# A change to a kernel

A Trainium2 kernel in raw Bass. Each change is traced through the code before it is run; then its result is given, and at the end why.

## The inputs

From the reference program:

~~~python
kernel_name = 'mk_early_fusion_embed_d2_tok_img1024_r4_cbd2b0'
~~~

The reference program's inputs, by name, type and shape:

~~~text
x: float32 [4, 3, 224, 224]
x_txt: int32 [4, 512]
mask_BS_i1_0: int32 [4, 512]
L0_tok_weight: float32 [256, 768]
L0_tok_class_token: float32 [1, 1, 256]
L0_tok_pos_embedding: float32 [1, 1, 256]
L0_txt_emb: float32 [28, 256]
L0_txt_pca_lookup: float32 [28, 20]
L0_txt_proj_w: float32 [20, 256]
L0_txt_proj_b: float32 [256]
L0_txt_fus_w: float32 [512, 256]
L0_txt_fus_b: float32 [256]
L0_txt_ln_g: float32 [256]
L0_txt_ln_b: float32 [256]
L0_attn_Wqkv: float32 [256, 768]
L0_attn_Wproj: float32 [256, 256]
L0_attn_lambda_q1: float32 [128]
L0_attn_lambda_k1: float32 [128]
L0_attn_lambda_q2: float32 [128]
L0_attn_lambda_k2: float32 [128]
L0_ffn_w_gate: float32 [1024, 256]
L0_ffn_w_up: float32 [1024, 256]
L0_ffn_w_down: float32 [256, 1024]
L1_attn_Wq: float32 [16, 256, 64]
L1_attn_bq: float32 [16, 64]
L1_attn_Wk: float32 [16, 256, 64]
L1_attn_bk: float32 [16, 64]
L1_attn_Wv: float32 [16, 256, 64]
L1_attn_bv: float32 [16, 64]
L1_attn_Wc: float32 [1024, 256]
L1_attn_bc: float32 [256]
L1_ffn_norm1_w: float32 [256]
L1_ffn_w1: float32 [1024, 256]
L1_ffn_act_scale: float32 [1]
L1_ffn_act_bias: float32 [1]
L1_ffn_norm2_w: float32 [1024]
L1_ffn_w2: float32 [256, 1024]
~~~

## The kernel

This version passes the check below. Parts that the changes do not touch are left out, as marked.

~~~python
from contextlib import ExitStack
import concourse.bass as bass
from concourse import mybir
F32 = mybir.dt.float32
BF16 = mybir.dt.bfloat16
I32 = mybir.dt.int32
ALU = mybir.AluOpType
ACT = mybir.ActivationFunctionType
AX = mybir.AxisListType
P = 128
B = 4
IMG = 224
PATCH = 16
NSIDE = IMG // PATCH
NPATCH = NSIDE * NSIDE
HALF = NPATCH // 2
TXT = 512
VOC = 28
T = 1 + NPATCH + TXT
NT = -(-T // P)
TP = NT * P
TAIL = T - (NT - 1) * P
TILES = B * NT
D = 256
DC = D // P
FF = 1024
FC = FF // P
MAGIC = 12582912.0
QEPS = 1e-5
LNEPS = 1e-5
FEAT = PATCH * PATCH * 3
class Kernel:
    def __init__(self, nc, args, out, ctx):
# ... lines 34 to 37 left out
        self.identf = self.sb(ctx, "identf", [P, P], F32)
        self.onesf = self.sb(ctx, "onesf", [P, P], F32)
# ... lines 40 to 45 left out
        self.w2T = self.sb(ctx, "w2T", [P, FC, D], BF16)
        self.tokT = self.sb(ctx, "tokT", [P, PATCH, D], BF16)
# ... lines 48 to 54 stand in the diff
        self.ys = dram("y_scratch", [B * TP, D])
    def sb(self, ctx, name, shape, dt):
        return ctx.enter_context(self.nc.sbuf_tensor(self.stage + name, shape, dt))
    def ps(self, ctx, name, shape, dt):
        return ctx.enter_context(self.nc.psum_tensor(self.stage + name, shape, dt))
    def sem(self, ctx, name):
        made = ctx.enter_context(self.nc.semaphore(self.stage + name))
        self.sems.append(made.num)
        return made
    def clear_semaphores(self):
        low, high = min(self.sems), max(self.sems) + 1
        assert len(set(self.sems)) == high - low
        with self.nc.Block() as block:
            @block.gpsimd
            def _(pool):
                pool.sem_clear(range(low, high))
WEIGHTS = ["L0_tok_weight", "L0_ffn_w_gate", "L0_ffn_w_up", "L0_ffn_w_down", "L1_ffn_w1", "L1_ffn_w2"]
TOK, GATE, UP, DOWN, W1, W2 = range(6)
# ... lines 73 to 76 left out
        sb = lambda n, s, t: k.sb(ctx, n, s, t)
# ... lines 78 to 83 left out
        scale = sb("scale", [P, 6], F32)
# ... lines 85 to 96 left out
        s_tr = k.sem(ctx, "transposed")
# ... lines 98 to 184 left out
def stage_embed(k):
    nc, a = k.nc, k.a
    COLS = 2 * NPATCH * PATCH
    TK = 2 * NPATCH
    k.stage = "embed_"
    with ExitStack() as ctx:
        sb = lambda n, s, t: k.sb(ctx, n, s, t)
        ps = lambda n, s, t=F32: k.ps(ctx, n, s, t)
        sem = lambda n: k.sem(ctx, n)
        x = sb("x", [P, COLS], F32)
        y = sb("y", [P, COLS], F32)
        xq = sb("xq", [P, COLS], BF16)
        mx = sb("mx", [P, TK], F32)
        ss = sb("ss", [P, TK], F32)
        tk = sb("tk", [P, 8, 8], F32)
        mxT, ssT, root, rr, mxn, dq, inv, sT = [tk[0:HALF, i, :] for i in range(8)]
# ... lines 201 to 203 left out
        clsp = sb("clsp", [1, D], F32)
        emb_out = sb("emb_out", [P, 8, D], F32)
        zero = sb("zero", [P, D], F32)
# ... lines 207 to 212 left out
        lng = sb("lng", [P, D], F32)
        lnb = sb("lnb", [P, D], F32)
        embT = sb("embT", [P, DC, VOC], F32)
        projT = sb("projT", [P, DC, 20], F32)
# ... lines 217 to 223 stand in the diff
        io_f = sb("io_f", [VOC, 1], F32)
# ... lines 225 to 237 stand in the diff
        ps_o = ps("ps_o", [P, 2, 512])
        ps_a = ps("ps_a", [P, 512])
        ps_b = ps("ps_b", [P, 2, 512])
        s_x = sem("x_loaded")
# ... lines 242 to 244 left out
        s_sq = sem("squared")
# ... lines 246 to 248 left out
        s_root = sem("root")
        s_bc = sem("scales_spread")
# ... lines 251 to 253 left out
        s_eo = sem("embed_out")
# ... lines 255 to 257 left out
        s_tx = sem("text_step")
        s_trt = sem("tables_step_pe")
        s_tbl = sem("tables_step")
        s_oh = sem("windows_ready")
        s_fp = sem("fused_pe")
        s_fu = sem("fused_ready")
# ... lines 264 to 272 stand in the diff
            def _(sp):
                sp.wait_ge(s_pad, 2)
                for b in range(B):
                    for ch in range(3):
                        dst = x[64 * (b // 2) + 16 * ch:64 * (b // 2) + 16 * ch + 16, :]
                        dst = dst.rearrange("p (j hh c) -> p j hh c", j=2, hh=NSIDE)[:, b % 2]
# ... lines 279 to 307 stand in the diff
                              a["x_txt"].rearrange("b t -> (b t)").rearrange("(a n) -> a n", a=1).to_broadcast([VOC, B * TXT])).then_inc(s_ids, 16)
                act.dma_start(msk_i[:, :, :].rearrange("p b t -> p (b t)"),
                              a["mask_BS_i1_0"].rearrange("b t -> (b t)").rearrange("(a n) -> a n", a=1).to_broadcast([VOC, B * TXT])).then_inc(s_ids, 16)
# ... lines 311 to 316 left out
                act.dma_start(lng[:, :], a["L0_txt_ln_g"].rearrange("(a n) -> a n", a=1).to_broadcast([P, D])).then_inc(s_tw, 16)
# ... lines 318 to 329 stand in the diff
                act.activation(sd, mv[:, :, 1], ACT.Sqrt, bias=k.epsc[:, 0:1]).then_inc(s_sd, 1)
            @block.vector
            def _(dve):
# ... lines 333 to 347 left out
                dve.wait_ge(s_trt, 1)
                dve.tensor_copy(embT[:, :, :], ps_a[:, 0:DC * VOC].rearrange("p (c v) -> p c v", c=DC)).then_inc(s_tbl, 1)
                dve.tensor_copy(projT[:, :, :], ps_a[:, 64:64 + DC * 20].rearrange("p (c v) -> p c v", c=DC)).then_inc(s_tbl, 1)
                dve.tensor_copy(pcaT[:, :], ps_a[0:20, 128:128 + VOC]).then_inc(s_tbl, 1)
# ... lines 352 to 362 stand in the diff
                dve.wait_ge(s_sq, 1)
                dve.tensor_reduce(ss[:, :], y[:, :].rearrange("p (t c) -> p t c", c=PATCH), AX.X, ALU.add).then_inc(s_red, 1)
                dve.wait_ge(s_trm, 1)
                rows = lambda m: m[0:HALF, :, :].rearrange("p t (b r) -> p b t r", b=2)[:, :, :, 0:48]
# ... lines 367 to 378 left out
                dve.tensor_tensor(sT, inv, rr, ALU.mult).then_inc(s_tk, 1)
                dve.wait_ge(s_bc, 1)
                dve.tensor_tensor(y[:, :].rearrange("p (t c) -> p t c", c=PATCH), x[:, :].rearrange("p (t c) -> p t c", c=PATCH),
# ... lines 382 to 410 stand in the diff
                for c in range(DC):
                    pe.transpose(ps_a[:, c * VOC:(c + 1) * VOC], emb[:, c * P:(c + 1) * P], k.identf[0:VOC, 0:VOC])
                    pe.transpose(ps_a[:, 64 + c * 20:64 + (c + 1) * 20], projw[:, c * P:(c + 1) * P], k.identf[0:20, 0:20])
                pe.transpose(ps_a[0:20, 128:128 + VOC], pca[:, :], k.identf[0:VOC, 0:VOC]).then_inc(s_trt, 1)
                pe.wait_ge(s_tbl, 3)
                for c in range(DC):
                    pe.matmul(ps_b[0:20, 0, 0:D], projT[:, c, :], fus[:, 2 + c, :], start=(c == 0), stop=(c == DC - 1))
                for c in range(DC):
                    pe.matmul(ps_b[0:VOC, 1, 0:D], embT[:, c, :], fus[:, c, :], start=(c == 0), stop=False)
# ... lines 420 to 427 stand in the diff
                        last = pe.transpose(dst[0:HALF, t, :], src[:, HALF * t:HALF * (t + 1)], k.identf[:, :])
                last.then_inc(s_trm, 1)
                pe.wait_ge(s_tk, 8)
                for t in range(8):
                    base, c0 = 64 * (t // 4), HALF * (t % 4)
                    last = pe.matmul(ps_bc[base:base + 64, c0:c0 + HALF], tk[0:HALF, 7, t:t + 1].to_broadcast([HALF, 64]),
# ... lines 434 to 439 stand in the diff
                        pe.wait_ge(s_eo, t - 1)
                    v = xq[base:base + 48, :].rearrange("p (t c) -> p t c", c=PATCH)
                    for px in range(PATCH):
# ... lines 443 to 463 stand in the diff
    with ExitStack() as ctx:
        sb = lambda n, s, t=F32: k.sb(ctx, n, s, t)
        sem = lambda n: k.sem(ctx, n)
        wqkv = sb("wqkv", [P, DC, 768])
        st6, mv, sd, rstd = sb("st6", [P, TILES, 6]), sb("mv", [P, TILES, 2]), sb("sd", [P, TILES]), sb("rstd", [P, TILES])
        xn, xT, o = sb("xn", [P, 2, D]), sb("xT", [P, 2, D]), sb("o", [P, 2, 768])
# ... lines 470 to 472 left out
        s_w, s_st, s_bn, s_sd, s_rs = sem("w_loaded"), sem("stats"), sem("bn"), sem("sd"), sem("rstd")
        s_xn, s_tr, s_xT, s_mm, s_oq, s_okv = sem("normed"), sem("transposed"), sem("xT_ready"), sem("projected"), sem("q_out"), sem("kv_out")
        s_dma = [sem(f"stored{i}") for i in range(2)]
        with nc.Block() as block:
            @block.sync
            def _(sp):
                sp.dma_start(wqkv[:, :, :], a["L0_attn_Wqkv"].rearrange("(c p) n -> p c n", p=P)).then_inc(s_w, 16)
                with sp.Fori(0, TILES // 2) as i:
                    for s in range(2):
# ... lines 482 to 484 left out
                        sp.dma_start(k.qs[rows, :], o[:, s, 0:512]).then_inc(s_dma[s], 16)
                        sp.dma_start(k.ks[rows, :], o[:, s, 512:640]).then_inc(s_dma[s], 16)
                        sp.dma_start(k.vs[rows, :], o[:, s, 640:768]).then_inc(s_dma[s], 16)
                for s in range(2):
# ... lines 489 to 498 stand in the diff
                    for s in range(2):
                        dve.wait_ge(s_tr, 2 * i + s + 1)
                        dve.tensor_scalar(xn[:, s, :], k.h[:, bass.ds(2 * i + s + 2, 1), :], mv[:, bass.ds(2 * i + s + 2, 1), 0:1],
                                          rstd[:, bass.ds(2 * i + s + 2, 1)], ALU.subtract, ALU.mult).then_inc(s_xn, 1)
# ... lines 503 to 505 left out
                for s in range(2):
                    dve.wait_ge(s_mm, TILES - 2 + s + 1)
                    dve.wait_ge(s_dma[s], 48 * (TILES // 2 - 1))
# ... lines 509 to 516 stand in the diff
                act.activation(xT[:, 1, :], ps_x[:, 1, 0:D], ACT.Copy).then_inc(s_xT, 1)
# ... lines 518 to 529 left out
            def _(pe):
# ... lines 531 to 555 left out
HD = 16
# ... lines 557 to 566 left out
PIECES = sorted(((j, q, n, B_AT[u] + c) for u, t in enumerate(B_TILES) for j, q, n, c in t), key=lambda x: (x[1] >= 512, x[0]))
# ... lines 568 to 582 left out
        sb = lambda n, s, t=F32: k.sb(ctx, n, s, t)
        sem = lambda n: k.sem(ctx, n)
# ... lines 585 to 599 left out
        zero = sb("zero", [P, 1])
# ... lines 601 to 934 left out
        sb = lambda n, s, t=F32: k.sb(ctx, n, s, t)
        sem = lambda n: k.sem(ctx, n)
# ... lines 937 to 939 left out
        zero = sb("zero", [P, D])
# ... lines 941 to 944 left out
        s_T, s_aT, s_Y, s_yT, s_st = sem("turned"), sem("aT_ready"), sem("projected"), sem("yT_ready"), [sem(f"y_stored{i}") for i in range(2)]
        s_z = [sem(f"z_loaded{i}") for i in range(4)]
        s_zt, s_zT, s_mm, s_h = sem("z_turned"), sem("zT_ready"), sem("z_projected"), sem("h_added")
# ... lines 948 to 1039 left out
def stage_ffn(k, second):
    nc, a = k.nc, k.a
    k.stage = "ffn1_" if second else "ffn0_"
    with ExitStack() as ctx:
        sb = lambda n, s, t=F32: k.sb(ctx, n, s, t)
# ... lines 1045 to 1051 stand in the diff
        sg = sb("sg", [P, 2, 512])
        hm = sb("hm", [P, 2, FF])
# ... lines 1054 to 1058 left out
        uc = sb("uc", [P, 4])
        cG = sb("cG", [P, 2])
        upT, downT, U1, U2 = (None, k.w2T, W1, W2) if second else (k.upT, k.downT, GATE, DOWN)
        firstT = k.w1T if second else k.gateT
        if second:
            n1, n2, sab = sb("n1", [P, D]), sb("n2", [P, FF]), sb("sab", [P, 2])
            sq, v0 = sb("sq", [P, FF]), sb("v0", [P, 2, FF])
# ... lines 1066 to 1070 left out
        s_st, s_bn, s_sd, s_sm = sem("stats"), sem("bn"), sem("sd"), sem("token_step")
        s_xh, s_ss, s_xr, s_xq = sem("normed"), sem("squares"), sem("rounded"), sem("xq_ready")
# ... lines 1073 to 1078 stand in the diff
        def turns(eng, turn):
            for t in range(4):
# ... lines 1081 to 1086 left out
        with nc.Block() as block:
            @block.sync
            def _(sp):
                if second:
                    row = lambda n: a[n].rearrange("(a n) -> a n", a=1)
                    sp.dma_start(n1[:, :], row("L1_ffn_norm1_w").to_broadcast([P, D])).then_inc(s_ld, 16)
                    sp.dma_start(n2[:, :], row("L1_ffn_norm2_w").to_broadcast([P, FF])).then_inc(s_ld, 16)
                    sp.dma_start(sab[:, 0:1], row("L1_ffn_act_scale").to_broadcast([P, 1])).then_inc(s_ld, 16)
                    sp.dma_start(sab[:, 1:2], row("L1_ffn_act_bias").to_broadcast([P, 1])).then_inc(s_ld, 16)
# ... lines 1096 to 1137 stand in the diff
                        if second:
                            dve.wait_ge(s_sg, 2 * t + half + 1)
                            dve.wait_ge(s_sq, t - 1) if not isinstance(t, int) or t >= 2 else None
# ... lines 1141 to 1149 left out
                def units(t, s):
                    tt = bass.ds(t, 1)
                    c = lambda j: col[:, s, j:j + 1]
                    dve.wait_ge(s_hm, 2 * t + 2)
                    dve.tensor_reduce(c(0), hm[:, s, :], AX.X, ALU.max, apply_absolute_value=True).then_inc(s_am, 1)
                    if second:
                        dve.wait_ge(s_rt, t + 1)
# ... lines 1157 to 1164 stand in the diff
                    dve.reciprocal(c(2), c(1)).then_inc(s_sc, 1)
                    dve.tensor_scalar(co[:, tt], c(1), uc[:, 0:1], None, ALU.mult).then_inc(s_sc, 1)
                    dve.wait_ge(s_sc, 4 * t + 3)
                    dve.tensor_scalar(c(6), c(2), factor, 127.0, ALU.mult, ALU.mult).then_inc(s_sc, 1)
# ... lines 1169 to 1172 left out
                def accumulate(t, s):
                    tt = bass.ds(t, 1)
# ... lines 1175 to 1177 left out
                def turn(t, s):
# ... lines 1179 to 1183 left out
                    if live(t) or t >= 3:
                        accumulate(t - 3, 1 - s)
# ... lines 1186 to 1201 stand in the diff
                    act.wait_ge(s_G, 2 * t - 2) if not isinstance(t, int) or t >= 2 else None
                    act.activation(xT[:, s, :], psX[:, 0:D], ACT.Copy).then_inc(s_xT, 1)
                    act.activation(cG[:, s:s + 1], cA[:, bass.ds(t, 1)], ACT.Copy).then_inc(s_cG, 1)
# ... lines 1205 to 1225 left out
                x_out(0, 0)
                def turn(t, s):
                    if live(t) or t < TILES:
# ... lines 1229 to 1244 stand in the diff
                    pe.wait_ge(s_xq, t + 1)
                    pe.wait_ge(s_xT, t)
                    for c in range(DC):
                        last = pe.transpose(psX[:, c * P:(c + 1) * P], xq[:, bass.ds(t, 1), c * P:(c + 1) * P].rearrange("p a n -> p (a n)"), k.ident[:, :])
                    last.then_inc(s_xt, 1)
# ... lines 1250 to 1274 left out
                    last.then_inc(s_D, 1)
                turn_x(0, 0)
# ... lines 1277 to 1286 stand in the diff
def stage_ffn0(k):
    stage_ffn(k, False)
def stage_ffn1(k):
    stage_ffn(k, True)
PAIRS = 8
# ... lines 1292 to 1294 left out
K_AT = [sum(KW[:j]) for j in range(NT)]
# ... lines 1296 to 1301 left out
def stage_attn1(k):
    nc, a = k.nc, k.a
    k.stage = "attn1_"
    with ExitStack() as ctx:
        sb = lambda n, s, t=F32: k.sb(ctx, n, s, t)
# ... lines 1307 to 1313 stand in the diff
        bq, bk = sb("bq", [P, PAIRS]), sb("bk", [P, PAIRS])
        bv, bc = sb("bv", [P, 16 * DK]), sb("bc", [P, D])
        q = sb("q", [P, 2, T])
        kz = sb("kz", [P, 2, 2, T])
# ... lines 1318 to 1322 left out
        psS = k.ps(ctx, "psS", [P, 4 * 512], F32)
        psO = k.ps(ctx, "psO", [P, 1024], F32)
# ... lines 1325 to 1330 stand in the diff
        s_q, s_k, s_v, s_qo, s_ko, s_vo = sem("q_made"), sem("k_made"), sem("v_made"), sem("q_out"), sem("k_out"), sem("v_out")
        s_S, s_max, s_exp, s_rcp, s_vp = sem("scores"), sem("maxima"), sem("exps"), sem("recips"), sem("vp_ready")
        s_pv, s_hT, s_W, s_h = sem("pv"), sem("hT_ready"), sem("out_projected"), sem("h_added")
# ... lines 1334 to 1346 left out
        with nc.Block() as block:
            @block.sync
            def _(sp):
# ... lines 1350 to 1364 left out
                with sp.Fori(1, NP // 2) as i:
                    for s in range(2):
                        sp.wait_ge(s_k, 2 * i + (s - 1))
                        load((2 * i + s) % PAIRS, s)
            @block.gpsimd
            def _(pool):
# ... lines 1371 to 1385 stand in the diff
                        pool.wait_ge(s_v, it + 1)
# ... lines 1387 to 1394 left out
                    if not isinstance(it, int) or 0 <= it < NP - 2:
                        copy_x(it + 2, s)
# ... lines 1397 to 1408 stand in the diff
                        if has(it, "S"):
# ... lines 1410 to 1412 left out
                            act.activation(e[0:rows, s, hh, K_AT[j]:K_AT[j] + KW[j]], psS[0:rows, 512 * S_BANK[u]:512 * S_BANK[u] + KW[j]], ACT.Exp,
                                           bias=negm[0:rows, s, u:u + 1], accum_out=sums[0:rows, s, u:u + 1]).then_inc(s_exp, 1)
                        if u == 11 and has(it, "V"):
                            act.wait_ge(s_pv, it)
                            act.activation(hT[:, 1 - s, 0:T], psO[:, 0:T], ACT.Copy).then_inc(s_hT, 1)
                act.wait_ge(s_init, 2)
# ... lines 1419 to 1436 stand in the diff
                    o = 1 - s
                    for what in ORDER:
# ... lines 1439 to 1461 left out
                        elif what[0] == "W":
                            half = int(what[1])
                            c0, n = ((0, 4), (4, 2))[half]
                            dst = k.h[:, bass.ds((it - 2) // PAIRS * NT + c0, n), :]
                            dve.wait_ge(s_W, 2 * (it - 2) + half + 1)
                            if half == 0:
                                dve.wait_ge(s_h, 2 * (it - 1))
                            dve.tensor_tensor(dst, dst, psP[:, 0:n * D].rearrange("p (c n) -> p c n", n=D), ALU.add).then_inc(s_h, 1)
# ... lines 1470 to 1489 stand in the diff
                    rows, w = K_ROWS[j], KW[j]
# ... lines 1491 to 1577 left out
        s_out = k.sem(ctx, "stored")
# ... lines 1579 to 1613 left out
~~~

## The check

Each version is built for the chip and then run in the instruction-level simulator with its race detector on. The run must end, and the outputs must be finite and agree with the reference within bounds. A version can fail by a data race, a semaphore race, a deadlock, NaN or inf, wrong values, a read of memory that it has not written, or a refusal by the build. The simulator fills memory that was never written with NaN and refuses most reads of bytes that still belong to an earlier tile. The race detector takes semaphore waits and drains, with what follows from them, as order. Queue order serves between TensorE's matmuls and transposes, except in the row-tile case below; on another engine it does not order a compute instruction's write after an earlier compute instruction's read, whatever the distance. It also counts as data races, when nothing orders them, two engines on one PSUM bank and 32-partition quadrant, reads included; two matmuls from different row tiles of one tiling mode into one bank and quadrant; and two Pool instructions in which different Q7 cores both read or both write the same 16 partitions, the cores being counted from each operand's start partition. A wait on an engine's compute instruction covers its earlier compute instructions. Most reads of SBUF or PSUM bytes last written under another tensor's name are refused, padding included.

## Change 1, to the kernel above

~~~diff
--- before.py
+++ after.py
@@ -48,7 +48,6 @@
         self.unit = self.sb(ctx, "unit", [P, 6], F32)
         self.epsc = self.sb(ctx, "epsc", [P, 3], F32)
         dram = lambda n, s, t=F32: nc.dram_tensor(n, s, t, kind="Internal").ap()
-        self.h0 = dram("h0_scratch", [B, TP, D])
         self.qs = dram("q_scratch", [B * TP, 512])
         self.ks = dram("k_scratch", [B * TP, 128])
         self.vs = dram("v_scratch", [B * TP, 128])
@@ -217,7 +216,7 @@
         pcaT = sb("pcaT", [20, VOC], F32)
         pp = sb("pp", [20, D], F32)
         tab1 = sb("tab1", [VOC, D], F32)
-        tab2 = sb("tab2", [VOC, D + 1], F32)
+        tab2 = sb("tab2", [VOC, D], F32)
         ids_i = sb("ids_i", [VOC, B, TXT], I32)
         msk_i = sb("msk_i", [VOC, B, TXT], I32)
         io_i = sb("io_i", [VOC, 1], I32)
@@ -225,13 +224,14 @@
         spare = k.att[0:VOC, :, :].rearrange("p t n -> p (t n)").rearrange("p (i b t) -> p i b t", i=3, b=B)
         ids, oh, mk = [spare[:, i, :, :] for i in range(3)]
         moh = sb("moh", [VOC, B, TXT + 2], F32)
-        win = sb("win", [VOC, B, TXT], F32)
+        win = ids
         NX = B * TXT // P
-        ln = sb("ln", [P, 8, NX], F32)
+        TB = TXT // P
+        ln = sb("ln", [P, 4, NX], F32)
         lens, rlen, sd, rstd = [ln[:, i, :] for i in range(4)]
         st6 = sb("st6", [P, NX, 6], F32)
         mv = sb("mv", [P, NX, 2], F32)
-        fused = k.h[:, 0:NX, :]
+        fused = sb("fused", [P, NX, D], F32)
         ps_mx = ps("ps_mx", [P, 4, P])
         ps_ss = ps("ps_ss", [P, 4, P])
         ps_bc = ps("ps_bc", [P, TK])
@@ -264,9 +264,10 @@
         s_st = sem("stats_step")
         s_sd = sem("sd_ready")
         s_nrm = sem("normed")
-        s_gm = sem("gained")
+        s_len = sem("window_lengths")
+        s_bn = sem("bn")
+        s_own = sem("own_part")
         s_bt = sem("biased")
-        s_out = sem("h0_written")
         s_h = sem("h_loaded")
         with nc.Block() as block:
             @block.sync
@@ -279,29 +280,29 @@
                         sp.dma_start(dst, a["x"][b, ch].rearrange("(hh py) c -> py hh c", py=PATCH)).then_inc(s_x, 16)
                 sp.dma_start(pos[:, :], a["L0_tok_pos_embedding"][0].to_broadcast([P, D])).then_inc(s_tw, 16)
                 sp.dma_start(cls[:, :], a["L0_tok_class_token"][0]).then_inc(s_tw, 16)
+                for b in range(B):
+                    sp.wait_ge(s_bt, TB * (b + 1))
+                    first = (1 + NPATCH) // P
+                    cut = P - (1 + NPATCH) % P
+                    text = fused[:, TB * b:TB * (b + 1), :]
+                    h_b = k.h[:, NT * b:NT * (b + 1), :]
+                    sp.dma_start(h_b[P - cut:P, first:first + TB, :], text[0:cut, :, :]).then_inc(s_h, 16)
+                    sp.dma_start(h_b[0:P - cut, first + 1:first + 1 + TB, :], text[cut:P, :, :]).then_inc(s_h, 16)
                 for t in range(8):
                     sp.wait_ge(s_eo, t + 1)
-                    b, half = t // 2, t % 2
-                    sp.dma_start(k.h0[b, 1 + half * HALF:1 + (half + 1) * HALF, :], emb_out[0:HALF, t, :]).then_inc(s_out, 16)
-                for b in range(B):
-                    sp.wait_ge(s_bt, 4 * b + 4)
-                    sp.dma_start(k.h0[b, 1 + NPATCH:T, :].rearrange("(c p) n -> p c n", p=P),
-                                 fused[:, 4 * b:4 * b + 4, :]).then_inc(s_out, 16)
-                sp.wait_ge(s_out, 16 * (8 + 4 + 8))
-                for b in range(B):
-                    sp.dma_start(k.h[:, NT * b:NT * (b + 1), :], k.h0[b].rearrange("(c p) n -> p c n", p=P)).then_inc(s_h, 16)
-                sp.wait_ge(s_h, 16 * B)
+                    first, row = t // 2 * NT, 1 + t % 2 * HALF
+                    for n in range(2):
+                        r0, r1 = (row, min(row + HALF, P)) if n == 0 else (P, row + HALF)
+                        if r0 < r1:
+                            at = r0 % P
+                            sp.dma_start(k.h[at:at + r1 - r0, first + r0 // P, :], emb_out[r0 - row:r1 - row, t, :]).then_inc(s_h, 16)
+                sp.wait_ge(s_h, 16 * (2 * B + B + 2 * B + 2 * B))
             @block.gpsimd
             def _(pool):
                 pool.iota(io_i[:, :], pattern=[[0, 1]], base=0, channel_multiplier=1).then_inc(s_io, 1)
                 pool.memset(zero[:, :], 0.0).then_inc(s_zero, 1)
                 pool.memset(moh[:, :, 0:1], 0.0).then_inc(s_io, 1)
                 pool.memset(moh[:, :, TXT + 1:TXT + 2], 0.0).then_inc(s_io, 1)
-                for t in range(NX):
-                    pool.wait_ge(s_nrm, t + 1)
-                    pool.tensor_tensor(fused[:, t, :], fused[:, t, :], lng[:, :], ALU.mult).then_inc(s_gm, 1)
-                    pool.wait_ge(s_gm, t + 1)
-                    pool.tensor_tensor(fused[:, t, :], fused[:, t, :], lnb[:, :], ALU.add).then_inc(s_bt, 1)
             @block.scalar
             def _(act):
                 act.dma_start(ids_i[:, :, :].rearrange("p b t -> p (b t)"),
@@ -318,12 +319,16 @@
                 act.dma_start(lnb[:, :], a["L0_txt_ln_b"].rearrange("(a n) -> a n", a=1).to_broadcast([P, D])).then_inc(s_tw, 16)
                 act.wait_ge(s_zero, 1)
                 for b in range(B):
-                    act.dma_start(k.h0[b, T:TP, :], zero[0:TP - T, :]).then_inc(s_out, 16)
+                    act.dma_start(k.h[TAIL:P, NT * (b + 1) - 1, :], zero[0:TP - T, :]).then_inc(s_h, 16)
                 act.wait_ge(s_cls, 1)
                 for b in range(B):
-                    act.dma_start(k.h0[b, 0:1, :], clsp[:, :]).then_inc(s_out, 16)
-                act.wait_ge(s_x, 16 * 12)
-                act.activation(y[:, :], x[:, :], ACT.Square).then_inc(s_sq, 1)
+                    act.dma_start(k.h[0:1, NT * b, :], clsp[:, :]).then_inc(s_h, 16)
+                for t in range(NX):
+                    if t == 4:
+                        act.wait_ge(s_x, 16 * 12)
+                        act.activation(y[:, :], x[:, :], ACT.Square).then_inc(s_sq, 1)
+                    act.wait_ge(s_fp, t + 1)
+                    act.activation(fused[:, t, :], ps_o[:, t % 2, 0:D], ACT.Copy).then_inc(s_own, 1)
                 act.wait_ge(s_tk, 1)
                 act.activation(root, ssT, ACT.Sqrt, bias=k.epsc[0:HALF, 1:2], scale=1.0 / FEAT).then_inc(s_root, 1)
                 act.wait_ge(s_st, NX)
@@ -352,11 +357,24 @@
                 dve.wait_ge(s_trt, 2)
                 dve.tensor_copy(pp[:, :], ps_b[0:20, 0, 0:D]).then_inc(s_tbl, 1)
                 dve.tensor_copy(tab1[:, :], ps_b[0:VOC, 1, 0:D]).then_inc(s_tbl, 1)
-                dve.memset(tab2[:, D:D + 1], 1.0).then_inc(s_tbl, 1)
                 dve.wait_ge(s_trt, 3)
-                dve.tensor_copy(tab2[:, 0:D], ps_a[0:VOC, 0:D]).then_inc(s_tbl, 1)
+                dve.tensor_copy(tab2[:, :], ps_a[0:VOC, 0:D]).then_inc(s_tbl, 1)
                 dve.wait_ge(s_tw, 16 * 10)
                 dve.tensor_tensor(clsp[:, :], cls[:, :], pos[0:1, :], ALU.add).then_inc(s_cls, 1)
+                dve.wait_ge(s_len, 1)
+                dve.tensor_scalar(lens, ps_mx[:, 0, 0:NX], 1.0, None, ALU.max).then_inc(s_fu, 1)
+                dve.wait_ge(s_fu, 1)
+                dve.reciprocal(rlen, lens).then_inc(s_fu, 1)
+                dve.wait_ge(s_fu, 2)
+                for t in range(NX):
+                    dve.wait_ge(s_own, t + 1)
+                    dve.scalar_tensor_tensor(out=fused[:, t, :], in0=ps_b[:, t % 2, 0:D], scalar=rlen[:, t:t + 1],
+                                             in1=fused[:, t, :], op0=ALU.mult, op1=ALU.add).then_inc(s_fu, 1)
+                    dve.wait_ge(s_fu, 3 + t)
+                    dve.bn_stats(st6[:, t, :], fused[:, t, :]).then_inc(s_bn, 1)
+                dve.wait_ge(s_bn, NX)
+                for t in range(NX):
+                    dve.bn_aggr(mv[:, t, :], st6[:, t, :]).then_inc(s_st, 1)
                 dve.wait_ge(s_x, 16 * 12)
                 dve.tensor_reduce(mx[:, :], x[:, :].rearrange("p (t c) -> p t c", c=PATCH), AX.X, ALU.max,
                                   apply_absolute_value=True).then_inc(s_red, 1)
@@ -382,29 +400,21 @@
                                   ps_bc[:, :].unsqueeze(2).to_broadcast([P, TK, PATCH]), ALU.mult).then_inc(s_y, 1)
                 dve.wait_ge(s_y, 1)
                 dve.tensor_scalar(xq[:, :], y[:, :], MAGIC, -MAGIC, ALU.add, ALU.add).then_inc(s_q, 1)
+                dve.wait_ge(s_sd, 1)
+                dve.reciprocal(rstd, sd).then_inc(s_st, 1)
+                dve.wait_ge(s_st, NX + 1)
+                def normed(t):
+                    dve.scalar_tensor_tensor(out=fused[:, t, :], in0=fused[:, t, :], scalar=mv[:, t, 0:1], in1=lng[:, :],
+                                             op0=ALU.subtract, op1=ALU.mult).then_inc(s_nrm, 1)
+                    dve.wait_ge(s_nrm, t + 1)
+                    dve.scalar_tensor_tensor(out=fused[:, t, :], in0=fused[:, t, :], scalar=rstd[:, t:t + 1], in1=lnb[:, :],
+                                             op0=ALU.mult, op1=ALU.add).then_inc(s_bt, 1)
                 for t in range(8):
+                    for n in range(NX // 8):
+                        normed(t * (NX // 8) + n)
                     dve.wait_ge(s_mm, t + 1)
                     dve.scalar_tensor_tensor(out=emb_out[0:HALF, t, :], in0=ps_o[0:HALF, t % 2, 0:D], scalar=dqw[0:HALF, t:t + 1],
                                              in1=pos[0:HALF, :], op0=ALU.mult, op1=ALU.add).then_inc(s_eo, 1)
-                for t in range(NX):
-                    dve.wait_ge(s_fp, t + 1)
-                    dve.tensor_scalar(lens[:, t:t + 1], ps_b[:, t % 2, D:D + 1], 1.0, None, ALU.max).then_inc(s_fu, 1)
-                    dve.wait_ge(s_fu, 4 * t + 1)
-                    dve.reciprocal(rlen[:, t:t + 1], lens[:, t:t + 1]).then_inc(s_fu, 1)
-                    dve.wait_ge(s_fu, 4 * t + 2)
-                    dve.tensor_scalar(fused[:, t, :], ps_b[:, t % 2, 0:D], rlen[:, t:t + 1], None, ALU.mult).then_inc(s_fu, 1)
-                    dve.wait_ge(s_fu, 4 * t + 3)
-                    dve.tensor_tensor(fused[:, t, :], fused[:, t, :], ps_o[:, t % 2, 0:D], ALU.add).then_inc(s_fu, 1)
-                    dve.wait_ge(s_fu, 4 * t + 4)
-                    dve.bn_stats(st6[:, t, :], fused[:, t, :]).then_inc(s_tx, 1)
-                    dve.wait_ge(s_tx, 7 + t)
-                    dve.bn_aggr(mv[:, t, :], st6[:, t, :]).then_inc(s_st, 1)
-                dve.wait_ge(s_sd, 1)
-                dve.reciprocal(rstd, sd).then_inc(s_st, 1)
-                dve.wait_ge(s_st, NX + 1)
-                for t in range(NX):
-                    dve.tensor_scalar(fused[:, t, :], fused[:, t, :], mv[:, t, 0:1], rstd[:, t:t + 1],
-                                      ALU.subtract, ALU.mult).then_inc(s_nrm, 1)
             @block.tensor
             def _(pe):
                 pe.wait_ge(s_tw, 16 * 10)
@@ -420,8 +430,19 @@
                 for c in range(DC):
                     pe.matmul(ps_b[0:VOC, 1, 0:D], projb[:, c:c + 1].to_broadcast([P, VOC]), fus[:, 2 + c, :], start=False, stop=False)
                 pe.matmul(ps_b[0:VOC, 1, 0:D], k.onesf[0:1, 0:VOC], fusb[:, :], start=False, stop=True).then_inc(s_trt, 1)
+                pe.wait_ge(s_tbl, 5)
+                pe.matmul(ps_a[0:VOC, 0:D], pcaT[:, :], pp[:, :], start=True, stop=True).then_inc(s_trt, 1)
+                pe.wait_ge(s_oh, 1)
+                for t in range(NX):
+                    last = pe.matmul(ps_mx[:, 0, t:t + 1], win[:, t // TB, P * (t % TB):P * (t % TB + 1)], k.onesf[0:VOC, 0:1], start=True, stop=True)
+                last.then_inc(s_len, 1)
                 pe.wait_ge(s_tbl, 6)
-                pe.matmul(ps_a[0:VOC, 0:D], pcaT[:, :], pp[:, :], start=True, stop=True).then_inc(s_trt, 1)
+                for t in range(NX):
+                    b, c0 = t // TB, P * (t % TB)
+                    if t >= 2:
+                        pe.wait_ge(s_fu, 2 + t - 1)
+                    pe.matmul(ps_o[:, t % 2, 0:D], oh[:, b, c0:c0 + P], tab1[:, :], start=True, stop=True)
+                    pe.matmul(ps_b[:, t % 2, 0:D], win[:, b, c0:c0 + P], tab2[:, :], start=True, stop=True).then_inc(s_fp, 1)
                 pe.wait_ge(s_red, 2)
                 for t in range(4):
                     for src, dst in ((mx, ps_mx), (ss, ps_ss)):
@@ -434,6 +455,7 @@
                                      k.identf[0:HALF, 0:HALF], start=True, stop=True)
                 last.then_inc(s_bc, 1)
                 pe.wait_ge(s_q, 1)
+                pe.wait_ge(s_fu, 2 + NX)
                 for t in range(8):
                     base, c0 = 64 * (t // 4), HALF * (t % 4)
                     if t >= 2:
@@ -443,21 +465,23 @@
                         last = pe.matmul(ps_o[0:HALF, t % 2, 0:D], v[:, c0:c0 + HALF, px], k.tokT[base:base + 48, px, :],
                                          start=(px == 0), stop=(px == PATCH - 1))
                     last.then_inc(s_mm, 1)
-                pe.wait_ge(s_eo, 8)
-                pe.wait_ge(s_oh, 1)
-                pe.wait_ge(s_tbl, 7)
-                for t in range(NX):
-                    b, c0 = t // 4, P * (t % 4)
-                    if t >= 2:
-                        pe.wait_ge(s_fu, 4 * (t - 1))
-                    pe.matmul(ps_o[:, t % 2, 0:D], oh[:, b, c0:c0 + P], tab1[:, :], start=True, stop=True)
-                    pe.matmul(ps_b[:, t % 2, 0:D + 1], win[:, b, c0:c0 + P], tab2[:, :], start=True, stop=True).then_inc(s_fp, 1)
-def norm_stats(dve, k, st6, mv, s_st, s_bn):
-    for t in range(TILES):
+def batch_tiles(b):
+    return range(b * NT, (b + 1) * NT) if b >= 0 else []
+def norm_stats(dve, k, b, st6, mv, s_st, s_bn):
+    for t in batch_tiles(b):
         dve.bn_stats(st6[:, t, :], k.h[:, t, :]).then_inc(s_bn, 1)
-    dve.wait_ge(s_bn, TILES)
-    for t in range(TILES):
+    dve.wait_ge(s_bn, (b + 1) * NT)
+    for t in batch_tiles(b):
         dve.bn_aggr(mv[:, t, :], st6[:, t, :]).then_inc(s_st, 1)
+def norm_root(act, k, b, mv, sd, s_st, s_sd):
+    act.wait_ge(s_st, (b + 1) * NT)
+    ts = slice(b * NT, (b + 1) * NT)
+    act.activation(sd[:, ts], mv[:, ts, 1], ACT.Sqrt, bias=k.epsc[:, 0:1]).then_inc(s_sd, 1)
+def norm_recip(dve, b, sd, rstd, s_sd, s_rs):
+    dve.wait_ge(s_sd, b + 1)
+    ts = slice(b * NT, (b + 1) * NT)
+    dve.reciprocal(rstd[:, ts], sd[:, ts]).then_inc(s_rs, 1)
+    dve.wait_ge(s_rs, b + 1)
 def stage_qkv(k):
     nc, a = k.nc, k.a
     k.stage = "qkv_"
@@ -489,10 +513,10 @@
                     sp.wait_ge(s_dma[s], 48 * (TILES // 2))
             @block.vector
             def _(dve):
-                norm_stats(dve, k, st6, mv, s_st, s_bn)
-                dve.wait_ge(s_sd, 1)
-                dve.reciprocal(rstd[:, :], sd[:, :]).then_inc(s_rs, 1)
-                dve.wait_ge(s_rs, 1)
+                for b in range(B):
+                    norm_stats(dve, k, b, st6, mv, s_st, s_bn)
+                for b in range(B):
+                    norm_recip(dve, b, sd, rstd, s_sd, s_rs)
                 for s in range(2):
                     dve.tensor_scalar(xn[:, s, :], k.h[:, s, :], mv[:, s, 0:1], rstd[:, s:s + 1], ALU.subtract, ALU.mult).then_inc(s_xn, 1)
                 with dve.Fori(0, TILES // 2 - 1) as i:
@@ -509,8 +533,8 @@
                     dve.tensor_copy(o[:, s, 512:768], ps_kv[:, s, 0:256]).then_inc(s_okv, 1)
             @block.scalar
             def _(act):
-                act.wait_ge(s_st, TILES)
-                act.activation(sd[:, :], mv[:, :, 1], ACT.Sqrt, bias=k.epsc[:, 0:1]).then_inc(s_sd, 1)
+                for b in range(B):
+                    norm_root(act, k, b, mv, sd, s_st, s_sd)
                 act.wait_ge(s_tr, 1)
                 act.activation(xT[:, 0, :], ps_x[:, 0, 0:D], ACT.Copy).then_inc(s_xT, 1)
                 act.wait_ge(s_tr, 2)
@@ -1045,7 +1069,7 @@
         sem = lambda n: k.sem(ctx, n)
         st6, mv = sb("st6", [P, TILES, 6]), sb("mv", [P, TILES, 2])
         tk = sb("tk", [P, 12, TILES])
-        sd, rstd, amax, lim, inv, cA, cB, ss, root, rr, mm_, qs = [tk[:, i, :] for i in range(12)]
+        sd, rstd, amax, lim, inv, cA, cB, ss, root, rr, shift, _ = [tk[:, i, :] for i in range(12)]
         xh = k.att
         xq = sb("xq", [P, TILES, D], BF16)
         xT = sb("xT", [P, 2, D], BF16)
@@ -1073,6 +1097,7 @@
         s_ld, s_magic, s_cG = sem("loaded"), sem("magic"), sem("unit_copied")
         s_xt, s_xT, s_G, s_sg, s_hm = sem("x_turned"), sem("xT_ready"), sem("products"), sem("gate_ready"), sem("hidden_ready")
         s_sc, s_am, s_hr, s_hq, s_ht, s_hT = sem("scale_step"), sem("hidden_max"), sem("hidden_rounded"), sem("hq_ready"), sem("h_turned"), sem("hT_ready")
+        s_rs, s_sh, s_gn, s_rt0 = sem("rstd"), sem("shift"), sem("gained"), sem("token_root")
         s_D, s_h, s_v0, s_sq, s_rt = sem("down"), sem("h_added"), sem("relu2_ready"), sem("hidden_squares"), sem("hidden_root")
         def live(t):
             return not isinstance(t, int)
@@ -1096,42 +1121,49 @@
                     sp.wait_ge(s_ld, 64)
             @block.vector
             def _(dve):
-                norm_stats(dve, k, st6, mv, s_st, s_bn)
-                dve.wait_ge(s_sd, 1)
-                dve.reciprocal(rstd, sd).then_inc(s_sm, 1)
-                dve.wait_ge(s_sm, 1)
-                for t in range(TILES):
-                    dve.tensor_scalar(xh[:, t, :], k.h[:, t, :], mv[:, t, 0:1], rstd[:, t:t + 1], ALU.subtract, ALU.mult).then_inc(s_xh, 1)
-                dve.wait_ge(s_xh, TILES)
-                n = 1
-                if second:
-                    dve.wait_ge(s_ld, 64)
-                    dve.wait_ge(s_ss, TILES)
-                    dve.tensor_tensor(xh[:, :, :], xh[:, :, :], n1[:, :].unsqueeze(1).to_broadcast([P, TILES, D]), ALU.mult).then_inc(s_xh, 1)
-                    dve.wait_ge(s_xh, TILES + 1)
-                dve.tensor_reduce(amax, xh[:, :, :], AX.X, ALU.max, apply_absolute_value=True).then_inc(s_sm, 1)
-                if second:
-                    dve.wait_ge(s_sd, 2)
-                    dve.reciprocal(rr, root).then_inc(s_sm, 1)
-                    dve.wait_ge(s_sm, 3)
-                    dve.tensor_tensor(amax, amax, rr, ALU.mult).then_inc(s_sm, 1)
-                    n = 3
-                dve.wait_ge(s_sm, n + 1)
-                dve.tensor_scalar(lim, amax, QEPS, 1.0 / 127.0, ALU.max, ALU.mult).then_inc(s_sm, 1)
-                dve.wait_ge(s_sm, n + 2)
-                dve.reciprocal(inv, lim).then_inc(s_sm, 1)
-                dve.tensor_scalar(cA, lim, k.unit[:, U1:U1 + 1], None, ALU.mult).then_inc(s_sm, 1)
-                dve.tensor_scalar(cB, lim, k.unit[:, UP:UP + 1], None, ALU.mult).then_inc(s_sm, 1)
                 dve.tensor_scalar(uc[:, 0:1], k.unit[:, U2:U2 + 1], 1.0 / 127.0, None, ALU.mult).then_inc(s_sm, 1)
-                dve.wait_ge(s_sm, n + 6)
-                if second:
-                    dve.tensor_tensor(inv, inv, rr, ALU.mult).then_inc(s_sm, 1)
-                    dve.wait_ge(s_sm, n + 7)
-                for t in range(TILES):
-                    dve.tensor_scalar(xh[:, t, :], xh[:, t, :], inv[:, t:t + 1], MAGIC, ALU.mult, ALU.add).then_inc(s_xr, 1)
-                for t in range(TILES):
-                    dve.wait_ge(s_xr, TILES)
-                    dve.tensor_scalar(xq[:, t, :], xh[:, t, :], -MAGIC, None, ALU.add).then_inc(s_xq, 1)
+                def norm_terms(b):
+                    ts = slice(b * NT, (b + 1) * NT)
+                    norm_recip(dve, b, sd, rstd, s_sd, s_rs)
+                    dve.scalar_tensor_tensor(out=shift[:, ts], in0=mv[:, ts, 0], scalar=-1.0, in1=rstd[:, ts],
+                                             op0=ALU.mult, op1=ALU.mult).then_inc(s_sh, 1)
+                norm_stats(dve, k, 0, st6, mv, s_st, s_bn)
+                norm_stats(dve, k, 1, st6, mv, s_st, s_bn)
+                norm_terms(0)
+                for b in range(B):
+                    ts = slice(b * NT, (b + 1) * NT)
+                    if b + 2 < B:
+                        norm_stats(dve, k, b + 2, st6, mv, s_st, s_bn)
+                    if b + 1 < B:
+                        norm_terms(b + 1)
+                    dve.wait_ge(s_xh, (b + 1) * NT)
+                    if second:
+                        dve.wait_ge(s_ld, 64)
+                        dve.wait_ge(s_ss, (b + 1) * NT)
+                        dve.tensor_tensor(xh[:, ts, :], xh[:, ts, :], n1[:, :].unsqueeze(1).to_broadcast([P, NT, D]), ALU.mult).then_inc(s_gn, 1)
+                        dve.wait_ge(s_gn, b + 1)
+                    n = 1 + b * (9 if second else 5)
+                    dve.tensor_reduce(amax[:, ts], xh[:, ts, :], AX.X, ALU.max, apply_absolute_value=True).then_inc(s_sm, 1)
+                    if second:
+                        dve.wait_ge(s_rt0, b + 1)
+                        dve.reciprocal(rr[:, ts], root[:, ts]).then_inc(s_sm, 1)
+                        dve.wait_ge(s_sm, n + 2)
+                        dve.tensor_tensor(amax[:, ts], amax[:, ts], rr[:, ts], ALU.mult).then_inc(s_sm, 1)
+                        n += 2
+                    dve.wait_ge(s_sm, n + 1)
+                    dve.tensor_scalar(lim[:, ts], amax[:, ts], QEPS, 1.0 / 127.0, ALU.max, ALU.mult).then_inc(s_sm, 1)
+                    dve.wait_ge(s_sm, n + 2)
+                    dve.reciprocal(inv[:, ts], lim[:, ts]).then_inc(s_sm, 1)
+                    dve.tensor_scalar(cA[:, ts], lim[:, ts], k.unit[:, U1:U1 + 1], None, ALU.mult).then_inc(s_sm, 1)
+                    dve.tensor_scalar(cB[:, ts], lim[:, ts], k.unit[:, UP:UP + 1], None, ALU.mult).then_inc(s_sm, 1)
+                    if second:
+                        dve.wait_ge(s_sm, n + 5)
+                        dve.tensor_tensor(inv[:, ts], inv[:, ts], rr[:, ts], ALU.mult).then_inc(s_sm, 2)
+                        n += 2
+                    dve.wait_ge(s_sm, n + 5)
+                    for t in batch_tiles(b):
+                        dve.wait_ge(s_ss if second else s_xh, t + 1)
+                        dve.tensor_scalar(xh[:, t, :], xh[:, t, :], inv[:, t:t + 1], MAGIC, ALU.mult, ALU.add).then_inc(s_xr, 1)
                 def hidden(t, s):
                     for half in range(2):
                         cols = slice(512 * half, 512 * half + 512)
@@ -1157,8 +1189,7 @@
                         dve.reciprocal(c(5), c(4)).then_inc(s_am, 1)
                         factor, base = c(5), 2 * t + 2
                     else:
-                        dve.tensor_copy(c(5), cB[:, tt]).then_inc(s_am, 1)
-                        factor, base = c(5), 2 * t + 2
+                        factor, base = cB[:, tt], t + 1
                     dve.wait_ge(s_am, base)
                     dve.tensor_scalar(c(1), c(0), factor, QEPS, ALU.mult, ALU.max).then_inc(s_sc, 1)
                     dve.wait_ge(s_sc, 4 * t + 1)
@@ -1186,16 +1217,25 @@
                 turns(dve, turn)
             @block.scalar
             def _(act):
-                act.wait_ge(s_st, TILES)
-                act.activation(sd, mv[:, :, 1], ACT.Sqrt, bias=k.epsc[:, 0:1]).then_inc(s_sd, 1)
-                if second:
-                    for t in range(TILES):
-                        act.wait_ge(s_xh, t + 1)
-                        act.wait_ge(s_ss, t)
-                        act.activation(sq[:, 0:D], xh[:, t, :], ACT.Square, accum_out=ss[:, t:t + 1]).then_inc(s_ss, 1)
-                    act.wait_ge(s_ss, TILES)
-                    act.activation(root, ss, ACT.Sqrt, bias=k.epsc[:, 2:3], scale=1.0 / D).then_inc(s_sd, 1)
-                act.wait_ge(s_sm, 9 if second else 7)
+                norm_root(act, k, 0, mv, sd, s_st, s_sd)
+                norm_root(act, k, 1, mv, sd, s_st, s_sd)
+                for b in range(B):
+                    ts = slice(b * NT, (b + 1) * NT)
+                    act.wait_ge(s_rs, b + 1)
+                    act.wait_ge(s_sh, b + 1)
+                    for t in batch_tiles(b):
+                        act.activation(xh[:, t, :], k.h[:, t, :], ACT.Identity, bias=shift[:, t:t + 1], scale=rstd[:, t:t + 1]).then_inc(s_xh, 1)
+                    if b + 2 < B:
+                        norm_root(act, k, b + 2, mv, sd, s_st, s_sd)
+                    if second:
+                        for t in batch_tiles(b):
+                            act.wait_ge(s_xh, t + 1)
+                            if t:
+                                act.wait_ge(s_ss, t)
+                            act.activation(sq[:, 0:D], xh[:, t, :], ACT.Square, accum_out=ss[:, t:t + 1]).then_inc(s_ss, 1)
+                        act.wait_ge(s_ss, (b + 1) * NT)
+                        act.activation(root[:, ts], ss[:, ts], ACT.Sqrt, bias=k.epsc[:, 2:3], scale=1.0 / D).then_inc(s_rt0, 1)
+                act.wait_ge(s_xr, (B - 1) * NT + 1)
                 func = ACT.Relu if second else ACT.Silu
                 def x_out(t, s):
                     act.wait_ge(s_xt, t + 1)
@@ -1229,16 +1269,21 @@
                         gates(t, s)
                     if live(t) or 1 <= t <= TILES:
                         rounding(t - 1, 1 - s)
+                    if live(t) or t + 1 < TILES:
+                        x_out(t + 1, 1 - s)
                     if second and (live(t) or t < TILES):
                         squares(t, s)
                     if live(t) or 2 <= t < TILES + 2:
                         h_out(t - 2, s)
-                    if live(t) or t + 1 < TILES:
-                        x_out(t + 1, 1 - s)
                 turns(act, turn)
             @block.gpsimd
             def _(pool):
                 pool.memset(uc[:, 1:2], MAGIC).then_inc(s_magic, 1)
+                pool.memset(uc[:, 2:3], -MAGIC).then_inc(s_magic, 1)
+                pool.wait_ge(s_magic, 2)
+                for t in range(TILES):
+                    pool.wait_ge(s_xr, t + 1)
+                    pool.tensor_tensor(xq[:, t, :], xh[:, t, :], uc[:, 2:3].to_broadcast([P, D]), ALU.add).then_inc(s_xq, 1)
             @block.tensor
             def _(pe):
                 def turn_x(t, s):
@@ -1277,10 +1322,10 @@
                 def turn(t, s):
                     if live(t) or t < TILES:
                         up(t, s)
+                    if live(t) or t + 1 < TILES:
+                        turn_x(t + 1, 1 - s)
                     if live(t) or 2 <= t < TILES + 2:
                         turn_h(t - 2, s)
-                    if live(t) or t + 1 < TILES:
-                        turn_x(t + 1, 1 - s)
                     if live(t) or t >= 3:
                         down(t - 3, 1 - s)
                 turns(pe, turn)
@@ -1307,7 +1352,7 @@
         sem = lambda n: k.sem(ctx, n)
         xall = k.att[:, :, :].rearrange("p t n -> p (t n)").rearrange("p (b c t) -> p b c t", b=B, c=DC)
         st6, mv, sd, rstd = sb("st6", [P, TILES, 6]), sb("mv", [P, TILES, 2]), sb("sd", [P, TILES]), sb("rstd", [P, TILES])
-        xn = sb("xn", [P, 2, D])
+        xn = sb("xn", [P, 4, D])
         xT = sb("xT", [P, 2, DC, TP])
         wq, wk = sb("wq", [P, 2, DC, 2, DK]), sb("wk", [P, 2, DC, 2, DK])
         wv, wc = sb("wv", [P, DC, 16 * DK]), sb("wc", [P, PAIRS, D])
@@ -1325,6 +1370,7 @@
         psP = k.ps(ctx, "psP", [P, 1024], F32)
         s_w, s_mask, s_init = sem("weights_loaded"), sem("masks"), sem("constants")
         s_st, s_bn, s_sd, s_rs = sem("stats"), sem("bn"), sem("sd"), sem("rstd")
+        s_kz = sem("keys_zeroed")
         s_xn, s_tr, s_xT = sem("normed"), sem("turned"), sem("xall_ready")
         s_wl = [sem(f"qk_weights{i}") for i in range(2)]
         s_bc, s_x = sem("bias_added"), sem("x_copied")
@@ -1371,15 +1417,16 @@
                 masks(pool, maskA, mask, s_mask)
                 pool.memset(hT[:, :, T:TP], 0.0).then_inc(s_init, 1)
                 pool.memset(sums[:, :, :], 1.0).then_inc(s_init, 1)
+                def copy_x(it, s):
+                    b = it // PAIRS
+                    pool.tensor_copy(xT[:, s, :, :], xall[:, bass.ds(b, 1), :, :].rearrange("p a c t -> p (a c) t")).then_inc(s_x, 1)
+                pool.wait_ge(s_xT, NT)
+                copy_x(0, 0)
+                copy_x(1, 1)
                 pool.wait_ge(s_w, 16 * 7)
                 pool.wait_ge(s_xn, TILES)
                 pool.tensor_tensor(k.h[:, :, :], k.h[:, :, :], bc[:, :].unsqueeze(1).to_broadcast([P, TILES, D]), ALU.add).then_inc(s_bc, 1)
                 pool.wait_ge(s_xT, TILES)
-                def copy_x(it, s):
-                    b = it // PAIRS
-                    pool.tensor_copy(xT[:, s, :, :], xall[:, bass.ds(b, 1), :, :].rearrange("p a c t -> p (a c) t")).then_inc(s_x, 1)
-                copy_x(0, 0)
-                copy_x(1, 1)
                 def period(it, par=None):
                     s = it % 2 if par is None else par
                     if not isinstance(it, int) or 0 <= it < NP - 2:
@@ -1397,12 +1444,13 @@
                 periods(pool, period)
             @block.scalar
             def _(act):
-                act.wait_ge(s_st, TILES)
-                act.activation(sd[:, :], mv[:, :, 1], ACT.Sqrt, bias=k.epsc[:, 0:1]).then_inc(s_sd, 1)
-                for t in range(TILES):
-                    act.wait_ge(s_tr, t + 1)
-                    b, c = t // NT, t % NT
-                    act.activation(xall[:, b, :, c * P:(c + 1) * P], psS[:, t % 2 * 512:t % 2 * 512 + D].rearrange("p (c n) -> p c n", c=DC), ACT.Copy).then_inc(s_xT, 1)
+                for b in range(B + 1):
+                    if b < B:
+                        norm_root(act, k, b, mv, sd, s_st, s_sd)
+                    for t in batch_tiles(b - 1):
+                        act.wait_ge(s_tr, t + 1)
+                        act.activation(xall[:, b - 1, :, t % NT * P:(t % NT + 1) * P],
+                                       psS[:, t % 4 * 512:t % 4 * 512 + D].rearrange("p (c n) -> p c n", c=DC), ACT.Copy).then_inc(s_xT, 1)
                 def period(it, par=None):
                     s = it % 2 if par is None else par
                     for u in range(12):
@@ -1419,18 +1467,18 @@
                 periods(act, period)
             @block.vector
             def _(dve):
-                norm_stats(dve, k, st6, mv, s_st, s_bn)
-                dve.wait_ge(s_sd, 1)
-                dve.reciprocal(rstd[:, :], sd[:, :]).then_inc(s_rs, 1)
-                dve.memset(kz[64:128, :, 0, :], 0.0).then_inc(s_rs, 1)
-                dve.memset(kz[0:64, :, 1, :], 0.0).then_inc(s_rs, 1)
-                dve.wait_ge(s_rs, 3)
-                for t in range(TILES):
-                    if t >= 2:
-                        dve.wait_ge(s_tr, t - 1)
-                    dve.tensor_scalar(xn[:, t % 2, :], k.h[:, t, :], mv[:, t, 0:1], rstd[:, t:t + 1], ALU.subtract, ALU.mult).then_inc(s_xn, 1)
+                for b in range(B + 1):
+                    if b < B:
+                        norm_stats(dve, k, b, st6, mv, s_st, s_bn)
+                    if b > 0:
+                        norm_recip(dve, b - 1, sd, rstd, s_sd, s_rs)
+                    for t in batch_tiles(b - 1):
+                        if t >= 4:
+                            dve.wait_ge(s_tr, t - 3)
+                        dve.tensor_scalar(xn[:, t % 4, :], k.h[:, t, :], mv[:, t, 0:1], rstd[:, t:t + 1], ALU.subtract, ALU.mult).then_inc(s_xn, 1)
+                dve.memset(kz[64:128, :, 0, :], 0.0).then_inc(s_kz, 1)
+                dve.memset(kz[0:64, :, 1, :], 0.0).then_inc(s_kz, 1)
                 dve.wait_ge(s_w, 16 * 7)
-                dve.wait_ge(s_bc, 1)
                 dve.memset(rs[:, :, :], 0.0).then_inc(s_h, 2)
                 def period(it, par=None):
                     s = it % 2 if par is None else par
@@ -1470,20 +1518,22 @@
                     if has(it, "S"):
                         dve.wait_ge(s_exp, 12 * it + 12)
                         dve.reciprocal(rs[:, s, :], sums[:, s, :]).then_inc(s_rcp, 1)
+                    if isinstance(it, int) and it == 1:
+                        dve.wait_ge(s_bc, 1)
                 periods(dve, period)
             @block.tensor
             def _(pe):
                 for t in range(TILES):
                     pe.wait_ge(s_xn, t + 1)
-                    if t >= 2:
-                        pe.wait_ge(s_xT, t - 1)
+                    if t >= 4:
+                        pe.wait_ge(s_xT, t - 3)
                     for c in range(DC):
-                        last = pe.transpose(psS[:, t % 2 * 512 + c * P:t % 2 * 512 + (c + 1) * P], xn[:, t % 2, c * P:(c + 1) * P], k.identf[:, :])
+                        last = pe.transpose(psS[:, t % 4 * 512 + c * P:t % 4 * 512 + (c + 1) * P], xn[:, t % 4, c * P:(c + 1) * P], k.identf[:, :])
                     last.then_inc(s_tr, 1)
                 pe.wait_ge(s_w, 16 * 7)
                 pe.wait_ge(s_mask, 4)
                 pe.wait_ge(s_init, 2)
-                pe.wait_ge(s_rs, 3)
+                pe.wait_ge(s_kz, 2)
                 pe.wait_ge(s_xT, TILES)
                 def scores(it, s, u):
                     j, hh = u // 2, u % 2
~~~

### Trace

1. Inventory. Embed: DRAM `h0` goes; `tab2` loses its ones column; `win` aliases `ids` in `k.att`; `fused` gets its own [P,16,256] tensor; `ln` shrinks; new `s_len`, `s_bn`, `s_own`. SP and ACT store straight into `k.h`; Pool loses gain and bias; ACT copies `ps_o` into `fused`; DVE and PE do the text before the patches. Norm helpers become per batch, used by qkv, ffn and attn1. Ffn: `xh` made by ACT, `xq` by Pool, new `s_sm` counts, `cB` used directly, two turn reorders. Attn1: four `xn` slots and four `psS` banks, `s_kz`, an earlier `copy_x`, a later `s_bc` wait.

2. Does direct placement fill all of `k.h`? T=709, NT=6, TAIL=69. Text starts at row 197, so `first`=1 and `cut`=59. Text partitions 0..58 go to 69..127 of tiles 1..4, and 59..127 go to 0..68 of tiles 2..5, ending at row 708. Zeros cover 69..127 of tile 5. Patches with t even cover rows 1..98 in one DMA. With t odd they cover 99..127, then rows 128..196 at partitions 0..68, from `emb_out` 29..97. The class token is row 0. No gaps and no overlaps.

3. Does `s_h` reach its wait? Text 8, zeros 4, patches 4 + 8 = 12, class 4: 28 DMAs. The wait is 16*(8+4+8+8)=16*28. Equal, so every DMA must land.

4. Space in embed. The sum in bytes: x and y 50176, xq 12544, mx/ss 3136, tk 256, emb_out 8192, zero and clsp 2048, lng/lnb 2048, embT/projT/pcaT 496, pp/tab1/tab2 3072, ids_i/msk_i 16384, moh 8224, ln/st6/mv 768, fused 16384, io_i and io_f 8: 123736. The unprinted locals (pos, cls, fus, emb, projw and so on) would be about 9300 by their uses. The persistent tensors would be about 79200 if `h` and `att` are 24576 each, five bf16 weights are 4096 each and tokT is 8192. That gives near 212240 against about 208 KiB. The declarations are partly left out, so the total cannot be settled. It is tight, and the growth is 16384-8192-4-256=7932. This remains a risk, not a finding.

5. `win = ids`. Are the ids needed after the window is written? The writing lines are left out. By name, ids feed `oh`, and windows come from `moh`. `oh` and `moh` are distinct buffers, and PE reads only `oh` and `win` after `s_oh`. Nothing printed conflicts.

6. Tables. `s_tbl` steps: embT 1, projT 2, pcaT 3, pp 4, tab1 5, tab2 6. PE waits 5 before using pp and pcaT, then 6 before it overwrites `ps_b` and reads tab2. The old sixth step was the memset. Both match.

7. Lengths. PE writes sixteen [128,1] columns in `ps_mx` bank 0, each start=True and none accumulated over. DVE reads after `s_len`. The later transposes into that bank follow `s_red` 2, which comes later on DVE. Column t sums `win` over VOC, the same value as the old ones column.

8. Text loop. At t=0 PE fills ps_o/ps_b bank 0 and `s_fp`=1; ACT copies, `s_own`=1; DVE multiplies and adds, `s_fu`=3. At t=2 PE waits 2+2-1=3: bank 0 was read by DVE, and by ACT before that through `s_own`. At t=15 PE waits 16, reached at t=13. The patch matmuls wait 18=2+16, the last. bn_stats waits 3+t, bn_aggr waits `s_bn` 16, and the ACT root waits `s_st` 16. All agree.

9. Can this ring deadlock? ACT holds Square at t=4 behind `s_x`, which needs only SP's input DMAs, issued ahead of SP's `s_bt` waits. DVE's x reduction comes after its text loop, and PE's `s_red` wait after its own. ACT's `s_cls` wait precedes `s_own`, and DVE sets it before `s_len`. No cycle.

10. `normed(t)`: (x-mean)*g, then *rstd+b, the same algebra as before. `rstd` is waited by `s_st` 17 and the in-place read by `s_nrm` t+1. SP waits 4(b+1) on `s_bt`. lng and lnb are covered by `s_tw` 160.

11. Norm helpers in qkv. `s_bn` and `s_st` wait 6, 12, 18, 24; roots raise `s_sd` to 1..4 and `s_rs` follows. ACT reads mv of batch b while DVE writes later columns, so the bytes are disjoint.

12. Ffn ring. ACT does roots 0 and 1. DVE does stats 0 and 1 and terms 0, then at b=0 stats 2 and terms 1, which needs root 1. ACT b=0 makes six `xh`, then root 2. DVE b=1 does stats 3, terms 2 (root 2 done), and waits `s_xh` 12. ACT b=1 needs `s_rs` 2, given at DVE b=0. At b=3 nothing further is demanded. It runs through.

13. `s_sm` counts. First ffn: uc gives 1, each batch 5. At b=0 n=1: reduce 2, lim 3, inv/cA/cB 6, waits 2, 3, 6. At b=3 n=16, final wait 21. Second: reduce 2, rr 3 (wait 3), amax 4 with n=3 (wait 4), lim 5, then 8 (wait 8), inv +2 gives 10, n=5 and wait 10; the next n=10. Exact.

14. ACT opens its main loop at `s_xr` 19, the first rounding of batch 3, after all of cA and cB. `sq` reuse follows `s_ss` 24. The gain multiply waits `s_ss` before overwriting `xh`.

15. Pool forms xq from `xh` and uc[:,2:3] after `s_magic` 2 and `s_xr` t+1. All operands are SBUF at partition 0 and each core stays on its own partitions. Adding -MAGIC is exact, and bf16 holds the integers up to 127. PE waits `s_xq` t+1.

16. `units`, first ffn: one `s_am` per token now, base t+1, and a [P,1] cB scalar at a register offset, the form qkv uses for rstd. Other readers of `s_am` may be in left-out lines.

17. Reorder. PE turn_x(t+1) waits x_out(t), done in the preceding ACT turn, and ACT x_out(t+1) waits that turn_x, which now comes sooner on PE. The xT slot is guarded by `s_G` 2t-2. For cG, `rounding(t-1)` still precedes on ACT; its wait is not printed, but it consumes DVE's scale, which follows hidden(t-1) and its `s_sg` wait.

18. Attn1. Slot t%4: DVE waits `s_tr` t-3, PE waits `s_xT` t-3. At t=4 both wait 1, and at t=23 both wait 20. Four banks fit psS. ACT root b precedes the copies of b-1, and DVE stats b precede tiles b-1, so no cycle. copy_x(0) and copy_x(1) read batch 0, complete at `s_xT` 6.

19. `s_bc`: DVE first adds into `k.h` at W for it=2, and `dve.wait_ge(s_bc, 1)` ends period 1. Live periods run W unconditionally with it-2, so 0 and 1 should be integer periods. `s_kz` 2 replaces `s_rs` 3 for the memsets.

20. Weighing. No fault follows from the printed lines. The riskiest new access is DVE/ACT/PE sharing ps_o and ps_b in the text loop, closed by `pe.wait_ge(s_fu, 2 + t - 1)`. What remains is embed's SBUF total and the unseen window lines. The forecast is a pass.

Verdict before the run: it passes the check (chance of passing: 81 in 100).

### Result

The version passed the check.

## Why change 1 passed

A near version was refused by the build:

~~~text
AssertionError: scalar_tensor_tensor: in0 and in1 cannot both be in PSUM; an instruction reads at most one non-scalar input from PSUM (copy one to SBUF first)
  line 1656, in kernel: early_fusion_kernel(nc, args, out)
  line 1635, in early_fusion_kernel: stage_embed(k)
  line 331, in stage_embed: @block.vector
  line 366, in _: dve.scalar_tensor_tensor(out=fused[:, t, :], in0=ps_b[:, t % 2, 0:D], scalar=rlen[:, t:t + 1],
~~~

From that version to this one:

~~~diff
--- before.py
+++ after.py
@@ -267,4 +267,5 @@
         s_len = sem("window_lengths")
         s_bn = sem("bn")
+        s_own = sem("own_part")
         s_bt = sem("biased")
         s_h = sem("h_loaded")
@@ -323,6 +324,10 @@
                 for b in range(B):
                     act.dma_start(k.h[0:1, NT * b, :], clsp[:, :]).then_inc(s_h, 16)
-                act.wait_ge(s_x, 16 * 12)
-                act.activation(y[:, :], x[:, :], ACT.Square).then_inc(s_sq, 1)
+                for t in range(NX):
+                    if t == 4:
+                        act.wait_ge(s_x, 16 * 12)
+                        act.activation(y[:, :], x[:, :], ACT.Square).then_inc(s_sq, 1)
+                    act.wait_ge(s_fp, t + 1)
+                    act.activation(fused[:, t, :], ps_o[:, t % 2, 0:D], ACT.Copy).then_inc(s_own, 1)
                 act.wait_ge(s_tk, 1)
                 act.activation(root, ssT, ACT.Sqrt, bias=k.epsc[0:HALF, 1:2], scale=1.0 / FEAT).then_inc(s_root, 1)
@@ -363,7 +368,7 @@
                 dve.wait_ge(s_fu, 2)
                 for t in range(NX):
-                    dve.wait_ge(s_fp, t + 1)
+                    dve.wait_ge(s_own, t + 1)
                     dve.scalar_tensor_tensor(out=fused[:, t, :], in0=ps_b[:, t % 2, 0:D], scalar=rlen[:, t:t + 1],
-                                             in1=ps_o[:, t % 2, 0:D], op0=ALU.mult, op1=ALU.add).then_inc(s_fu, 1)
+                                             in1=fused[:, t, :], op0=ALU.mult, op1=ALU.add).then_inc(s_fu, 1)
                     dve.wait_ge(s_fu, 3 + t)
                     dve.bn_stats(st6[:, t, :], fused[:, t, :]).then_inc(s_bn, 1)
~~~

The text loop could most easily have broken where two matmul results in PSUM are combined. The near version gave `dve.scalar_tensor_tensor` `in0=ps_b[:, t % 2, 0:D]` with `in1=ps_o[:, t % 2, 0:D]`, and the builder's message refuses exactly that pair. The Trainium skill's PSUM page gives the chip's side: a VectorE instruction takes at most one tensor input from PSUM, and a second is read as zeros with no error. Pointer scalars do not count, and `rlen` lies in SBUF in any case.

Here `act.activation(fused[:, t, :], ps_o[:, t % 2, 0:D], ACT.Copy).then_inc(s_own, 1)` brings one part to SBUF. `in1=fused[:, t, :]` then leaves `ps_b` as the only PSUM input.

The extra engine is ordered. ACT waits `s_fp` t+1, and DVE waits `s_own` t+1 before its in-place update raises `s_fu` to 3+t. From t=2, `pe.wait_ge(s_fu, 2 + t - 1)` holds PE until the update of t-2: 3 at t=2, 16 at t=15. That update followed ACT's read, so both readers have left the bank when PE writes it again. `pe.wait_ge(s_fu, 2 + NX)` waits for 18 before the patches reuse `ps_o`.

The trace in hindsight. The forecast was right. Step 8 decided it: the order among PE, ACT and DVE over `ps_o`, `ps_b` and `fused` recounts correctly, with waits of 3 and 16 and a last value of 18. Missing is the operand rule: no step counts the PSUM inputs of the new `scalar_tensor_tensor`, which is what refused the near version. Step 4 rested on guessed sizes of left-out buffers, and its doubt is settled because the build found space. Steps 5, 16, 17 and 19 leaned partly on unprinted lines (the window writes, other `s_am` readers, the wait in `rounding`, the integer periods); the pass shows no fault there in the simulator.

To carry over. When a change fuses a multiply and an add over two matmul results into one VectorE instruction, count its non-scalar PSUM inputs. If one part goes through SBUF on another engine, check that PE's reuse wait covers that engine's read too.
